# A change to a kernel

A Trainium2 kernel in Tile. Each change is traced through the code before it is run; then its result is given, and at the end why.

## The inputs

From the reference program:

~~~python
kernel_name = 'mk_macaron_d1_jaxref_r2_50e679'
~~~

The reference program's inputs, by name, type and shape:

~~~text
L0_attn_x: float32 [4, 4096, 512]
L0_attn_qkv_w: float32 [1536, 512]
L0_attn_qkv_b: float32 [1536]
L0_attn_rpb: float32 [16, 25]
L0_attn_proj_w: float32 [512, 512]
L0_attn_proj_b: float32 [512]
L0_ffn_weight: float32 [512, 512]
L0_ffn_bias: float32 [512]
~~~

## The kernel

This version passes the check below. Parts that the changes do not touch are left out, as marked.

~~~python
from contextlib import ExitStack
import concourse.bass as bass
import concourse.tile as tile
from concourse import mybir
from concourse.masks import make_identity
from concourse._compat import with_exitstack
F32 = mybir.dt.float32
F16 = mybir.dt.float16
BF16 = mybir.dt.bfloat16
I32 = mybir.dt.int32
F8 = mybir.dt.float8e4
AF = mybir.ActivationFunctionType
ALU = mybir.AluOpType
AX = mybir.AxisListType
PSUM = bass.MemoryType.PSUM
DRAM = bass.MemoryType.DRAM
P = 128
HEADS = 16
NK = 13
NS = NK // 2
QN = 30
KN = QN + NK - 1
QR = 32
KV = 3 * KN
GROUP = 4
GT = GROUP * P
MAXB = 18
PSB = 6
RING = 8 * P
QB = 32
Q_MAX = 7.5
Q_EPS = 1e-30
LN_EPS = 1e-5
F8_SCALE = 64.0
BELOW_ONE = 1.0 - 2.0 ** -24
MASKED = -1e38
XS = 4.0
PS = 1024.0
QO, KO, VO, PO, FO = 0, 512, 1024, 1536, 2048
# ... lines 40 to 52 left out
):
    nc = tc.nc
    n_batch, length, dim = x.shape
    xf = x.rearrange("b l c -> (b l) c")
    of = out.rearrange("b l c -> (b l) c")
    KC = dim // P
    D = dim // HEADS
    NB = dim // QB
    NREL = 2 * NK - 1
    NT = n_batch * length // P
    NG = length // GT
    QSCALE = D ** -0.5
    assert D == QB == 32 and KC == 4 and rpb.shape == (HEADS, NREL) and length % GT == 0
    const = ctx.enter_context(tc.tile_pool(name="const", bufs=1))
    dram = ctx.enter_context(tc.tile_pool(name="dram", bufs=2, space=DRAM))
    ps_m = ctx.enter_context(tc.tile_pool(name="ps_m", bufs=3, space=PSUM))
    ps_s = ctx.enter_context(tc.tile_pool(name="ps_s", bufs=1, space=PSUM))
    ps_v = ctx.enter_context(tc.tile_pool(name="ps_v", bufs=1, space=PSUM))
    xp = ctx.enter_context(tc.tile_pool(name="xp", bufs=23))
    yp = ctx.enter_context(tc.tile_pool(name="yp", bufs=1))
    sm = ctx.enter_context(tc.tile_pool(name="sm", bufs=2))
    q8p = ctx.enter_context(tc.tile_pool(name="q8p", bufs=1))
    hlp = ctx.enter_context(tc.tile_pool(name="hlp", bufs=1))
    xtp = ctx.enter_context(tc.tile_pool(name="xtp", bufs=3))
    x2p = ctx.enter_context(tc.tile_pool(name="x2p", bufs=2))
    vtp = ctx.enter_context(tc.tile_pool(name="vtp", bufs=2))
    ident = const.tile([P, P], F32, name="ident")
    make_identity(nc, ident)
    nudge = const.tile([P, 1], F32, name="nudge")
    nc.gpsimd.memset(nudge, -(2.0 ** -28) * (1 + 2.0 ** -10))
    least = const.tile([P, 2 * NB], F32, name="least")
    nc.vector.memset(least, F8_SCALE * XS * Q_EPS)
    p_scale = const.tile([P, MAXB], F32, name="p_scale")
    nc.vector.memset(p_scale, PS)
    minus_half = const.tile([P, 2], F32, name="minus_half")
    nc.gpsimd.memset(minus_half, -0.5)
    wt = const.tile([P, 2, KC, 5 * dim], F16, name="wt")
    half_ffn_b = const.tile([P, dim], F32, name="half_ffn_b")
    after_b = const.tile([P, dim], F32, name="after_b")
    qk_b = const.tile([P, 2, KC], F32, name="qk_b")
    coef = const.tile([P, 4], F32, name="coef")
    cf, cp, alpha = coef[:, 0:1], coef[:, 1:2], coef[:, 2:3]
    table = const.tile([P, 3, KC, KN], F32, name="table")
    halo = const.tile([P, KC, 2, 2, KN], F16, name="halo")
    def bc(t, n):
        return t.unsqueeze(2).to_broadcast([t.shape[0], t.shape[1], n])
    def blocks(t):
        return t.rearrange("p (n q) -> p n q", q=QB)
    def product(pm, lhs, rhs):
        n = 0
        for a, b in ((0, 1), (1, 0), (0, 0)):
            for c in range(KC):
                nc.tensor.matmul(
                    pm, lhs(a, c), rhs(b, c), start=(n == 0), stop=(n == 3 * KC - 1)
                )
                n += 1
    slots = {}
    def begin(slot, stage, rank=5):
        slots.setdefault(slot, []).append((rank, stage))
    def run_slot(slot):
        for _, stage in sorted(slots.pop(slot, ()), key=lambda e: e[0]):
            for n, rank in stage:
                begin(slot + n, stage, rank)
                break
    xs, ys = {}, {}
    def load(t):
        xs[t] = xp.tile([P, dim], F32, tag="x", name=f"x{t}")
        nc.sync.dma_start(out=xs[t], in_=xf[t * P : (t + 1) * P, :])
    def statistics(t, which, mv):
        st = sm.tile([P, 6], F32, tag=f"st{which}", name=f"st{which}_{t}")
        nc.vector.bn_stats(st, xs[t])
        nc.vector.bn_aggr(mv, st)
    def factors(t, which, mv, n=1):
        rs = sm.tile([P, n], F32, tag=f"rs{which}{n}", name=f"rs{which}_{t}")
        nc.gpsimd.tensor_scalar(
            rs, mv[:, :n, 1], XS ** -2, LN_EPS * XS ** -2, ALU.mult, ALU.add
        )
        nc.gpsimd.tensor_tensor(rs, rs, minus_half[:, :n], ALU.pow)
        nb = sm.tile([P, n], F32, tag=f"nb{which}{n}", name=f"nb{which}_{t}")
        if n == 1:
            nc.gpsimd.tensor_scalar(nb, mv[:, 0, 0:1], rs, -1.0, ALU.mult, ALU.mult)
        else:
            nc.gpsimd.tensor_tensor(nb, mv[:, :n, 0], rs, ALU.mult)
            nc.gpsimd.tensor_scalar(nb, nb, -1.0, None, ALU.mult)
        return rs, nb
    def high(y, hl):
        nc.scalar.copy(hl[:, :, 0, :], y)
    def low(y, hl, dst):
        nc.vector.tensor_tensor(hl[:, :, 1, :], y, hl[:, :, 0, :], ALU.subtract)
        nc.sync.dma_start_transpose(out=dst, in_=hl.rearrange("p u s k -> p (u s k)"))
    together = {}
    def enlist(slot, t, which):
        together.setdefault(slot, ([], []))[0].append((t, which))
    def moments(slot, t, which):
        tiles, mv = together[slot]
        if not mv:
            mv.append(sm.tile([P, 2, 2], F32, tag="mv", bufs=4, name=f"mv{slot}"))
        statistics(t, which, mv[0][:, tiles.index((t, which)), :])
    def quantised_norms(slot):
        tiles, mv = together.pop(slot)
        n = len(tiles)
        rs, nb = factors(slot, "q", mv[0], n)
        yield 1, 1
        spare = tiles[0][0] >= NT - GROUP - 1
        if spare:
            y = xp.tile([P, dim], F32, tag="x", name=f"yq{slot}").unsqueeze(1)
        else:
            y = yp.tile([P, 2, dim], F32, tag="yq", bufs=2, name=f"yq{slot}")[:, :n]
        for u, (t, _) in enumerate(tiles):
            nc.scalar.activation(
                y[:, u], xs[t], AF.Identity, bias=nb[:, u : u + 1], scale=rs[:, u : u + 1]
            )
        yield 1, 1
        yb = y.rearrange("p u (n q) -> p (u n) q", q=QB)
        sc = sm.tile([P, 2 * NB], F32, tag="sc", bufs=4, name=f"sc{slot}")[:, : n * NB]
        nc.vector.tensor_reduce(sc, yb, AX.X, ALU.max, apply_absolute_value=True)
        nc.vector.scalar_tensor_tensor(
            sc, sc, F8_SCALE / Q_MAX, least[:, : n * NB], ALU.mult, ALU.max
        )
        r = sm.tile([P, 2 * NB], F32, tag="r", bufs=4, name=f"r{slot}")[:, : n * NB]
        nc.vector.reciprocal(r, sc)
        yield 1, 1
        nc.gpsimd.tensor_tensor(yb, yb, bc(r, QB), ALU.mult)
        yield 1, 1
        q8 = q8p.tile([P, 2, dim], F8, tag="q8", name=f"q8_{slot}")[:, :n]
        nc.scalar.activation(q8, y, AF.Identity, bias=nudge, saturate=False)
        yield 1, 3
        nc.gpsimd.tensor_tensor(
            yb, q8.rearrange("p u (n q) -> p (u n) q", q=QB), bc(sc, QB), ALU.mult
        )
        yield 1, 3
        if spare:
            hl = xp.tile([P, dim], F32, tag="x", name=f"hlq{slot}").bitcast(F16)
            hl = hl.rearrange("p (u s k) -> p u s k", u=1, s=2)
        else:
            hl = hlp.tile([P, 2, 2, dim], F16, tag="hlq", name=f"hlq{slot}")[:, :n]
        high(y, hl)
        yield 1, 1
        if tiles[0][0] in HELD and tiles[0][1] == "n3":
            xT = xp.tile([P, dim], F32, tag="x", name=f"xT{slot}").bitcast(F16)
            xT = xT.rearrange("p (u s c q) -> p u s c q", u=1, s=2, c=KC)
        else:
            xT = xtp.tile([P, 2, 2, KC, P], F16, tag="xT", name=f"xT{slot}")
        low(y, hl, xT[:, :n].rearrange("p u s c q -> p (u s c) q"))
        for u, (t, _) in enumerate(tiles):
            ys[t] = xT[:, u]
    def ffn(t, which):
        xT = ys.pop(t)
        pm = ps_m.tile([P, dim], F32, tag="mm", name=f"pm{which}_{t}")
        product(
            pm, lambda s, c: xT[:, s, c, :], lambda s, c: wt[:, s, c, FO : FO + dim]
        )
        yield 1, 8
        nc.vector.scalar_tensor_tensor(xs[t], pm, cf, xs[t], ALU.mult, ALU.add)
    def first_half(t):
        yield from ffn(t, "f1")
        yield 1, 2
        mv = sm.tile([P, 1, 2], F32, tag="mvn2", name=f"mvn2_{t}")
        statistics(t, "n2", mv[:, 0, :])
        yield 1, 2
        rs, nb = factors(t, "n2", mv)
        yield 1, 2
        y = yp.tile([P, 1, dim], F32, tag="yn2", bufs=1, name=f"yn2_{t}")
        nc.scalar.activation(y[:, 0], xs[t], AF.Identity, bias=nb, scale=rs)
        hl = hlp.tile([P, 1, 2, dim], F16, tag="hln2", name=f"hln2_{t}")
        high(y, hl)
        yield 2, 2
        g, i = divmod(t, GROUP)
        if i == 0:
            x2[g] = x2p.tile([P, 2, KC, GROUP, P], F16, tag="x2", name=f"x2_{g}")
        low(y, hl, x2[g][:, :, :, i, :].rearrange("p s c q -> p (s c) q"))
    x2 = {}
    v_dram = {}
    def values(t):
        g, i = divmod(t, GROUP)
        b, in_batch = divmod(t * P, length)
        if in_batch == 0:
            v_dram[b] = dram.tile([2, length, dim], F16, tag="vd", name=f"vd{b}")
        xg = x2[g]
        pm = ps_m.tile([P, dim], F32, tag="mm", name=f"pmv_{t}")
        product(pm, lambda s, c: xg[:, s, c, i, :], lambda s, c: wt[:, s, c, VO : VO + dim])
        yield 1, 7
        vt = vtp.tile([P, 2, dim], F16, tag="vt", name=f"vt{t}")
        nc.scalar.copy(vt[:, 0, :], pm)
        nc.vector.tensor_tensor(vt[:, 1, :], pm, vt[:, 0, :], ALU.subtract)
        nc.sync.dma_start(
            out=v_dram[b][:, in_batch : in_batch + P, :].rearrange("s l c -> l s c"), in_=vt
        )
    n_blocks = -(-length // QN)
    def span(j):
        q0 = min(j * QN, length - QN)
        return q0, min(max(q0 - NS, 0), length - KN)
    def kind(j):
        return 1 if j == 0 else 2 if j == n_blocks - 1 else 0
    def late(j):
        return QR - QN if j == n_blocks - 1 else 0
# ... lines 249 to 251 left out
        first = done
# ... lines 253 to 259 left out
    def item_of(m):
        g, c = divmod(m, KC)
        return g // NG, g % NG, c
    def project_qk(m):
        b, g, c = item_of(m)
        xg = x2[b * NG + g]
        t = qkp.tile([P, 2, 2, KN + GT], F16, tag="qk", name=f"qk{m}")
        qk[m] = t
        pms = []
        def project(s):
            pm = ps_m.tile([P, GT], F32, tag="mm", name=f"pmqk{s}_{m}")
            pms.append(pm)
            o = (QO, KO)[s] + c * P
            product(
                pm,
                lambda a, kc: wt[:, a, kc, o : o + P],
                lambda a, kc: xg[:, a, kc].rearrange("p i q -> p (i q)"),
            )
        def put_high(s):
            bias = qk_b[:, s, c : c + 1]
            nc.scalar.activation(t[:, s, 0, KN:], pms[s], AF.Identity, bias=bias)
        def put_low(s):
            bias = qk_b[:, s, c : c + 1]
            nc.vector.scalar_tensor_tensor(
                t[:, s, 1, KN:], pms[s], bias, t[:, s, 0, KN:], ALU.add, ALU.subtract
            )
# ... lines 286 to 301 left out
    def load_stack(b, g, pair):
        j0, j1 = group_blocks[g]
        st = vsp.tile([P, MAXB, 2 * P], F16, tag="vs", name=f"vs{b}_{g}_{pair}")
# ... lines 305 to 322 left out
    def softmax(m):
# ... lines 324 to 327 left out
        ps = ps_s.tile([P, 3, 2, 256], F32, tag="s", name=f"ps{m}")
# ... lines 329 to 340 left out
        def pieces(i, e):
            while i < e:
                u, w = divmod(i, PSB)
                whole = max((e - i) // PSB, 1) if w == 0 else 1
                f = min(e, (u + whole) * PSB)
                yield slice(u, u + whole), slice(w, w + (f - i) // whole)
                i = f
        yield 1, 9
        sf = sfp.tile([P, MAXB, KN], F32, tag="sf", name=f"sf{m}")
        s4 = sf.rearrange("p (u w) k -> p u w k", w=PSB)
        p4 = ps[:, :, :, : PSB * KN].rearrange("p u a (w k) -> p a u w k", k=KN)
        first = 1 if kind(j0) == 1 else 0
# ... lines 353 to 363 left out
        top = sm.tile([P, MAXB], F32, tag="top", name=f"top{m}")
# ... lines 365 to 368 left out
        nc.scalar.activation(s, s, AF.Exp, scale=alpha)
        yield 1, 4
        total = sm.tile([P, MAXB], F32, tag="total", name=f"total{m}")
# ... lines 372 to 383 left out
        pT = ptp.tile([P, MAXB, P], F16, tag="pT", name=f"pT{m}")
        nc.sync.dma_start_transpose(out=pT[:, :n, :], in_=p[:, :n, :].rearrange("p n k -> p (n k)"))
        probs[m] = pT
    def attend(m):
# ... lines 388 to 394 left out
        pv = ps_v.tile([P, 2, 512], F32, tag="v", name=f"pv{m}")
# ... lines 396 to 435 left out
    def project_out(t, slot):
        r = t * P % RING
        pm = ps_m.tile([P, dim], F32, tag="mm", name=f"pmo_{t}")
        product(
            pm, lambda s, c: ring[:, s, c, r : r + P], lambda s, c: wt[:, s, c, PO : PO + dim]
        )
        yield 1, 8
        nc.vector.scalar_tensor_tensor(xs[t], pm, cp, xs[t], ALU.mult, ALU.add)
        moments(slot, t, "n3")
    def second_half(t):
        yield from ffn(t, "f2")
        nc.sync.dma_start(out=of[t * P : (t + 1) * P, :], in_=xs.pop(t))
    EARLY = 3
    STEP = 7
    F1, V, QK, SC, PV, OUT, F2 = 5, 2 * STEP + 6, 5 * STEP + 3, 6 * STEP, 8 * STEP + 3, 13 * STEP + 2, 12
    SOON = 5
    def n1_slot(t):
        if t < EARLY:
            return t - 10
        return t * STEP - 10 if t >= SOON else 4 * (t - EARLY) + 1
    def first_slot(t):
        return t * STEP + F1 if t >= SOON else 3 * t + F1
    def add_bias(t, b):
        nc.gpsimd.tensor_tensor(xs[t], xs[t], b, ALU.add)
    def one(f, *args):
        f(*args)
        return
        yield
    HELD = range(NT - 15, NT - 7)
    LAST = NT - GROUP - 1
    def out_slot(t):
        i = t - LAST
        if i >= 0:
            return (n_items - 1) * STEP + PV + 3 + 2 * i
        if i >= 1 - GROUP:
            return LAST * STEP + PV + 21 + 4 * i
        return t * STEP + OUT
    def second_slot(t):
        i = t - LAST
        if t in HELD:
            return (n_items - 1) * STEP + PV - (16, 13, 10, 6, 5, 4, 3, 2)[t - HELD[0]]
        if i in (-2, -1):
            return out_slot(NT - 1) + 3 + i
        return out_slot(t) + F2
    for t in range(NT):
        k = t * STEP
        begin(k - 18 if t >= SOON else first_slot(0) - 23 + t, one(load, t), 0)
        enlist(n1_slot(t), t, "n1")
        if not 0 < t < EARLY:
            begin(n1_slot(t) - 1, one(moments, n1_slot(t), t, "n1"), 1)
        begin(first_slot(t), first_half(t))
        begin(first_slot(t) + (V - F1 if t >= SOON else 8), values(t))
        begin(first_slot(t), one(add_bias, t, half_ffn_b), 8)
        at = out_slot(t)
        begin(at - 5, one(add_bias, t, after_b), 8)
        enlist(at + 2, t, "n3")
        begin(at, project_out(t, at + 2))
        begin(at + 6 if t < LAST else second_slot(t) - 2, one(add_bias, t, half_ffn_b), 8)
        begin(second_slot(t), second_half(t))
    for slot in together:
# ... lines 496 to 507 left out
    with tc.tile_pool(name="setup", bufs=1) as sp, tc.tile_pool(name="scratch", bufs=2) as scr:
        fw = sp.tile([P, KC, dim], F32, name="fw")
        b12 = sp.tile([3 * KC, P], F32, name="b12")
        rp = sp.tile([HEADS, NREL + 2 * (QR - 1)], F32, name="rp")
        for o in range(KC):
            nc.sync.dma_start(out=fw[:, o, :], in_=ffn_w[o * P : (o + 1) * P, :])
        nc.scalar.dma_start(out=half_ffn_b, in_=ffn_b.partition_broadcast(P))
        nc.scalar.dma_start(out=after_b, in_=proj_b.partition_broadcast(P))
        nc.scalar.dma_start(out=b12, in_=qkv_b.rearrange("(c p) -> c p", p=P))
        nc.gpsimd.memset(rp, 0.0)
        nc.scalar.dma_start(out=rp[:, QR - 1 : QR - 1 + NREL], in_=rpb)
        ctx.enter_context(tc.manual_schedule())
        rows = {}
        sq = sp.tile([P, 5 * KC], F32, name="sq")
        chunks = (8, 9, 10, 11, 0, 4, 1, 5, 2, 6, 3, 7, 12, 13, 14, 15)
        def load_rows(o):
            w, i = (qkv_w, o) if o < 3 * KC else (proj_w, o - 3 * KC)
            rows[o] = xp.tile([P, dim], F32, tag="x", name=f"rows{o}")
            nc.sync.dma_start(out=rows[o], in_=w[i * P : (i + 1) * P, :])
        def square(o):
            src = fw[:, o - 4 * KC, :] if o >= 4 * KC else rows[o]
            junk = scr.tile([P, dim], BF16, tag="junk", name=f"junk{o}")
            nc.scalar.activation(junk, src, AF.Square, accum_out=sq[:, o : o + 1])
        for o in range(4 * KC, 5 * KC):
            square(o)
        top5 = sp.tile([P, 5], F32, name="top5")
        up = sp.tile([P, 5], F32, name="up")
        down = sp.tile([P, 5], F32, name="down")
        def powers(lo, hi):
            w = hi - lo
            nc.vector.tensor_reduce(
                top5[:, lo:hi], sq[:, lo * KC : hi * KC].rearrange("p (m c) -> p m c", c=KC),
                AX.X, ALU.max,
            )
            ptn = ps_m.tile([P, 512], F32, tag="mm", name=f"ptn{lo}")
            nc.tensor.transpose(ptn[:w, :P], top5[:, lo:hi], ident)
            ones_w = sp.tile([w, P], F32, name=f"ones{lo}")
            nc.gpsimd.memset(ones_w, 1.0)
            yield 1, 9
            most = sp.tile([w, 1], F32, name=f"most{lo}")
            nc.vector.tensor_reduce(most, ptn[:w, :P], AX.X, ALU.max)
            diag = sp.tile([w, w], F32, name=f"diag{lo}")
            nc.vector.tensor_scalar(diag, ident[:w, :w], most, 2.0, ALU.mult, ALU.mult)
            pb = ps_m.tile([P, 512], F32, tag="mm", name=f"pb{lo}")
            nc.tensor.matmul(pb[:, :w], ones_w, diag, start=True, stop=True)
            yield 1, 9
            e = sp.tile([P, w], I32, name=f"e{lo}")
            nc.vector.tensor_copy(e.bitcast(F32), pb[:, :w])
            nc.vector.tensor_scalar(e, e, 23, None, ALU.logical_shift_right)
            nc.vector.tensor_scalar(e, e, 131, None, ALU.add)
            nc.vector.tensor_scalar(e, e, 1, None, ALU.logical_shift_right)
            nc.vector.tensor_scalar(e, e, 97, None, ALU.max)
            u, d = up[:, lo:hi].bitcast(I32), down[:, lo:hi].bitcast(I32)
            nc.vector.tensor_scalar(u, e, -1, 264, ALU.mult, ALU.add)
            nc.vector.tensor_scalar(u, u, 23, None, ALU.logical_shift_left)
            nc.vector.tensor_scalar(d, e, -10, None, ALU.add)
            nc.vector.tensor_scalar(d, d, 23, None, ALU.logical_shift_left)
        def put_weights(o, hl):
            return nc.sync.dma_start_transpose(
                out=wt.rearrange("p s c o -> p (s c) o")[:, :, o * P : (o + 1) * P],
                in_=hl.rearrange("p s k -> p (s k)"),
            )
        def small(name):
            return sp.tile([P, KC * NB], F32, name=name)
        w_abs, w_sc, w_hi, w_lo, w_r = (
            small(s) for s in ("w_abs", "w_sc", "w_hi", "w_lo", "w_r")
        )
        def split_scale():
            nc.vector.tensor_scalar(
                w_hi.bitcast(I32), w_sc.bitcast(I32), -4096, None, ALU.bitwise_and
            )
            nc.vector.tensor_tensor(w_lo, w_sc, w_hi, ALU.subtract)
        for o in range(KC):
            nc.vector.tensor_reduce(
                w_abs[:, o * NB : (o + 1) * NB], blocks(fw[:, o, :]), AX.X, ALU.max,
                apply_absolute_value=True,
            )
        first = min(slots)
        for slot in range(first, n1_slot(1)):
            run_slot(slot)
        for o in chunks:
            load_rows(o)
        ffn_power = powers(4, 5)
        next(ffn_power)
        nc.scalar.activation(half_ffn_b, half_ffn_b, AF.Copy, scale=0.5)
        norms = {t: quantised_norms(n1_slot(t)) for t in range(EARLY)}
        def step(g, n=1):
            for _ in range(n):
                next(g, None)
        step(norms[0])
        nc.vector.tensor_scalar(w_sc, w_abs, 1.0 / Q_MAX, None, ALU.mult)
        split_scale()
        next(ffn_power)
        ptb = ps_m.tile([P, 512], F32, tag="mm", name="ptb")
        nc.tensor.transpose(ptb[:, : 3 * KC], b12, ident[: 3 * KC, : 3 * KC])
        bT = sp.tile([P, 3 * KC], F32, name="bT")
        nc.vector.tensor_copy(bT, ptb[:, : 3 * KC])
        b2 = sp.tile([P, 3 * KC], F32, name="b2")
        nc.vector.scalar_tensor_tensor(b2, bT, 2.0 ** -8, bT, ALU.mult, ALU.mult)
        step(norms[0])
        nc.vector.scalar_tensor_tensor(w_abs, w_hi, -Q_MAX, w_abs, ALU.mult, ALU.add)
        nc.vector.scalar_tensor_tensor(w_abs, w_lo, -Q_MAX, w_abs, ALU.mult, ALU.add)
        nc.vector.scalar_tensor_tensor(w_sc, w_abs, 1.0 / Q_MAX, w_sc, ALU.mult, ALU.add)
        nc.vector.tensor_scalar(w_sc, w_sc, Q_EPS, None, ALU.max)
        nc.vector.reciprocal(w_r, w_sc)
        split_scale()
        step(norms[0])
        for _ in ffn_power:
            pass
        w_back = small("w_back")
        nc.vector.tensor_scalar(w_back, w_sc, up[:, 4:5], F8_SCALE, ALU.mult, ALU.mult)
        nc.vector.tensor_scalar(cf, down[:, 4:5], 0.5 / XS, None, ALU.mult)
        def large(name, o, dt=F32):
            return scr.tile([P, NB, QB], dt, tag=name, name=f"{name}{o}")
        def quantise(o):
            fwb = blocks(fw[:, o, :])
            def per(t):
                return bc(t[:, o * NB : (o + 1) * NB], QB)
            qh, q0, u = large("wqh_", o, F16), large("wq0_", o), large("wu_", o)
            nc.vector.tensor_tensor(qh, fwb, per(w_r), ALU.mult)
            yield
            for b in (w_hi, w_lo):
                nc.vector.tensor_tensor(u, qh, per(b), ALU.mult)
                yield
                nc.vector.tensor_tensor(fwb, fwb, u, ALU.subtract)
                yield
            nc.vector.tensor_tensor(q0, fwb, per(w_r), ALU.mult)
            yield
            nc.vector.tensor_tensor(q0, q0, qh, ALU.add)
            yield
            q0f = q0.rearrange("p n q -> p (n q)")
            nc.vector.scalar_tensor_tensor(q0f, q0f, BELOW_ONE, q0f, ALU.mult, ALU.min)
            yield
            qi = q0f.bitcast(I32)
            nc.vector.tensor_scalar(qi, qi, 1, None, ALU.bitwise_or)
            w8 = large("w8_", o, F8)
            nc.scalar.activation(
                w8.rearrange("p n q -> p (n q)"), q0f, AF.Copy, scale=1.0 / F8_SCALE,
                saturate=False,
            )
            yield
            nc.vector.tensor_tensor(fwb, w8, per(w_back), ALU.mult)
            hl = scr.tile([P, 2, dim], F16, tag="whl", bufs=4, name=f"whlf{o}")
            nc.scalar.copy(hl[:, 0, :], fw[:, o, :])
            yield
            nc.vector.tensor_tensor(hl[:, 1, :], fw[:, o, :], hl[:, 0, :], ALU.subtract)
            put_weights(4 * KC + o, hl)
        ready = [quantise(o) for o in range(KC)]
        def both(o, n):
            for _ in range(n):
                step(ready[o])
                step(ready[o + 1])
        step(norms[0])
        both(0, 4)
        step(norms[0])
        for o in chunks[:4]:
            square(o)
        moments(n1_slot(1), 1, "n1")
        both(0, 2)
        step(norms[0])
        step(norms[1], 2)
        both(0, 3)
        step(norms[0])
        moments(n1_slot(2), 2, "n1")
        both(0, 1)
        for o in chunks[4:8]:
            square(o)
        step(norms[0])
        both(2, 2)
        both(0, 1)
        for o in chunks[8:12]:
            square(o)
        step(norms[1], 2)
        both(2, 2)
        step(norms[1])
        step(norms[2], 2)
        both(2, 2)
        step(norms[1])
        for o in chunks[12:]:
            square(o)
        both(2, 3)
        step(norms[2])
        both(2, 1)
        step(norms[1])
        both(2, 1)
        step(norms[1])
        step(norms[2], 5)
        nc.vector.tensor_tensor(sq[:, : 3 * KC], sq[:, : 3 * KC], b2, ALU.add)
        def put_scaled(o):
            s = up[:, o // KC : o // KC + 1]
            hl = scr.tile([P, 2, dim], F16, tag="whl", bufs=4, name=f"whl{o}")
            nc.scalar.activation(hl[:, 0, :], rows[o], AF.Copy, scale=s)
            yield 1, 9
            nc.vector.scalar_tensor_tensor(
                hl[:, 1, :], rows[o], s, hl[:, 0, :], ALU.mult, ALU.subtract
            )
            put_weights(o, hl)
        su, sd = up, down
        tab = sp.tile([P, 1], F32, name="tab")
        vb = sp.tile([P, KC], F32, name="vb")
        def scales():
            yield from powers(0, 4)
            nc.vector.tensor_scalar(cp, sd[:, 2:3], sd[:, 3:4], 1.0 / XS, ALU.mult, ALU.mult)
            nc.vector.tensor_scalar(
                alpha, sd[:, 0:1], sd[:, 1:2], QSCALE * XS ** -2, ALU.mult, ALU.mult
            )
            nc.vector.tensor_scalar(
                tab, su[:, 0:1], su[:, 1:2], XS ** 2 / QSCALE, ALU.mult, ALU.mult
            )
            for s in (0, 1):
                nc.vector.tensor_scalar(
                    qk_b[:, s, :], bT[:, s * KC : (s + 1) * KC], su[:, s : s + 1], XS,
                    ALU.mult, ALU.mult,
                )
            nc.vector.tensor_scalar(
                vb, bT[:, 2 * KC :], su[:, 2:3], XS, ALU.mult, ALU.mult
            )
        def attention_bias():
            vbx = sp.tile([P, 2, KC, P], F16, name="vbx")
            nc.scalar.copy(vbx[:, 0], bc(vb, P))
            nc.vector.tensor_tensor(vbx[:, 1], bc(vb, P), vbx[:, 0], ALU.subtract)
            yield 3, 9
            pmb = ps_m.tile([P, dim], F32, tag="mm", name="pmb")
            product(pmb, lambda s, c: vbx[:, s, c, :], lambda s, c: wt[:, s, c, PO : PO + dim])
            yield 1, 9
            nc.vector.scalar_tensor_tensor(after_b, pmb, cp, after_b, ALU.mult, ALU.add)
        W = NREL + 2 * (QR - 1)
        rd = dram.tile([HEADS, QR, W], F32, tag="rd", name="rd")
        nc.sync.dma_start(out=rd, in_=rp.unsqueeze(1).to_broadcast([HEADS, QR, W]))
        shifted = sp.tile([P, KC, KN + NK - 1], F32, name="shifted")
# ... lines 738 to 745 left out
        mask = sp.tile([QR, 3, KN], F32, name="mask")
        nc.gpsimd.memset(mask, 0.0)
        def keep(k, lo, hi, base, key, query):
            nc.gpsimd.affine_select(
                mask[:, k, lo:hi], mask[:, k, lo:hi], pattern=[[key, hi - lo]],
                compare_op=ALU.is_ge, fill=MASKED, base=base + key * lo, channel_multiplier=query,
            )
# ... lines 753 to 759 left out
        masks = sp.tile([P, 3, KN], F32, name="masks")
        for h in range(4):
            nc.sync.dma_start(out=masks[h * QR : (h + 1) * QR], in_=mask)
        def put_table():
            for k, at in enumerate((NS, NK - 1, skip)):
                nc.vector.scalar_tensor_tensor(
                    table[:, k], shifted[:, :, at : at + KN], tab[:P],
                    masks[:, k : k + 1, :].to_broadcast([P, KC, KN]), ALU.mult, ALU.add,
                )
        begin(0, scales(), 9)
        for slot, o in zip((3, 4, 5, 6, 12, 15, 18, 20, 22, 24, 26, 28, 29, 30, 31, 32), chunks):
            begin(slot, put_scaled(o), 9)
        begin(33, attention_bias(), 9)
        begin(26, one(put_table), 9)
        slot = first
        while slot < QK:
            run_slot(slot)
            slot += 1
    att = ctx.enter_context(tc.tile_pool(name="att", bufs=1))
    qkp = ctx.enter_context(tc.tile_pool(name="qkp", bufs=2))
    sfp = ctx.enter_context(tc.tile_pool(name="sfp", bufs=2))
    ptp = ctx.enter_context(tc.tile_pool(name="ptp", bufs=2))
    vsp = ctx.enter_context(tc.tile_pool(name="vsp", bufs=2))
    ring = att.tile([P, 2, KC, RING], F16, name="ring")
    p_tile = att.tile([P, MAXB, P], F16, name="p")
# ... lines 785 to 788 left out
_INS = [
# ... lines 790 to 792 left out
def kernel(**inputs):
# ... lines 794 to 798 left out
    for name in _INS:
        a = _np.ascontiguousarray(inputs[name])
        arrays[f"in_{name}_dram"] = a
        args.append(
            nc.dram_tensor(
# ... lines 804 to 807 left out
    args.append(nc.dram_tensor("out_dram", shape, F32, kind="ExternalOutput").ap())
# ... lines 809 to 813 left out
~~~

## The check

Each version is built for the chip and then run in the instruction-level simulator with its race detector on. The run must end, and the outputs must be finite and agree with the reference within bounds. A version can fail by a data race, a semaphore race, a deadlock, NaN or inf, wrong values, a read of memory that it has not written, or a refusal by the build. The simulator fills memory that was never written with NaN and refuses most reads of bytes that still belong to an earlier tile. Tile gives a tile its slot at its first write; tiles of one tag take their slots in the order in which the code first writes them, while other ready work may be reordered; a deadlock over slots is found when the kernel is built.

## Change 1, to the kernel above

~~~diff
--- before.py
+++ after.py
@@ -151,6 +151,7 @@
     def quantised_norms(slot):
         tiles, mv = together.pop(slot)
         n = len(tiles)
+        mult = nc.vector if slot in N1[:2] else nc.gpsimd
         rs, nb = factors(slot, "q", mv[0], n)
         yield 1, 1
         spare = tiles[0][0] >= NT - GROUP - 1
@@ -172,16 +173,16 @@
         r = sm.tile([P, 2 * NB], F32, tag="r", bufs=4, name=f"r{slot}")[:, : n * NB]
         nc.vector.reciprocal(r, sc)
         yield 1, 1
-        nc.gpsimd.tensor_tensor(yb, yb, bc(r, QB), ALU.mult)
+        mult.tensor_tensor(yb, yb, bc(r, QB), ALU.mult)
         yield 1, 1
         q8 = q8p.tile([P, 2, dim], F8, tag="q8", name=f"q8_{slot}")[:, :n]
         nc.scalar.activation(q8, y, AF.Identity, bias=nudge, saturate=False)
         yield 1, 3
-        nc.gpsimd.tensor_tensor(
+        mult.tensor_tensor(
             yb, q8.rearrange("p u (n q) -> p (u n) q", q=QB), bc(sc, QB), ALU.mult
         )
         yield 1, 3
-        if spare:
+        if spare or slot in (N1[1], N1[4]):
             hl = xp.tile([P, dim], F32, tag="x", name=f"hlq{slot}").bitcast(F16)
             hl = hl.rearrange("p (u s k) -> p u s k", u=1, s=2)
         else:
@@ -196,25 +197,43 @@
         low(y, hl, xT[:, :n].rearrange("p u s c q -> p (u s c) q"))
         for u, (t, _) in enumerate(tiles):
             ys[t] = xT[:, u]
-    def ffn(t, which):
+    begun = {}
+    def begin_ffn(t):
+        xT, n = ys[t], dim // 2
+        pm = ps_m.tile([P, dim], F32, tag="mm", name=f"pmf1_{t}")
+        product(pm[:, :n], lambda s, c: xT[:, s, c, :], lambda s, c: wt[:, s, c, FO : FO + n])
+        begun[t] = pm, n
+    def ffn(t, which, wait=1):
         xT = ys.pop(t)
-        pm = ps_m.tile([P, dim], F32, tag="mm", name=f"pm{which}_{t}")
+        if which == "f1" and t in begun:
+            pm, n = begun.pop(t)
+        else:
+            pm, n = ps_m.tile([P, dim], F32, tag="mm", name=f"pm{which}_{t}"), 0
         product(
-            pm, lambda s, c: xT[:, s, c, :], lambda s, c: wt[:, s, c, FO : FO + dim]
+            pm[:, n:], lambda s, c: xT[:, s, c, :], lambda s, c: wt[:, s, c, FO + n : FO + dim]
         )
-        yield 1, 8
+        yield wait, 8
         nc.vector.scalar_tensor_tensor(xs[t], pm, cf, xs[t], ALU.mult, ALU.add)
     def first_half(t):
-        yield from ffn(t, "f1")
-        yield 1, 2
+        soon = t < SOON
+        yield from ffn(t, "f1", (2 if t in begun else 3) if soon else 1)
+        if not soon:
+            yield 1, 2
         mv = sm.tile([P, 1, 2], F32, tag="mvn2", name=f"mvn2_{t}")
         statistics(t, "n2", mv[:, 0, :])
-        yield 1, 2
+        if not soon:
+            yield 1, 2
         rs, nb = factors(t, "n2", mv)
-        yield 1, 2
-        y = yp.tile([P, 1, dim], F32, tag="yn2", bufs=1, name=f"yn2_{t}")
+        yield 3 if soon else 1, 2
+        spare = soon and t % 2 == 1
+        if spare:
+            y = xp.tile([P, 1, dim], F32, tag="x", name=f"yn2_{t}")
+            hl = xp.tile([P, 1, dim], F32, tag="x", name=f"hln2_{t}").bitcast(F16)
+            hl = hl.rearrange("p u (s k) -> p u s k", s=2)
+        else:
+            y = yp.tile([P, 1, dim], F32, tag="yn2", bufs=1, name=f"yn2_{t}")
+            hl = hlp.tile([P, 1, 2, dim], F16, tag="hln2", name=f"hln2_{t}")
         nc.scalar.activation(y[:, 0], xs[t], AF.Identity, bias=nb, scale=rs)
-        hl = hlp.tile([P, 1, 2, dim], F16, tag="hln2", name=f"hln2_{t}")
         high(y, hl)
         yield 2, 2
         g, i = divmod(t, GROUP)
@@ -448,13 +467,12 @@
     EARLY = 3
     STEP = 7
     F1, V, QK, SC, PV, OUT, F2 = 5, 2 * STEP + 6, 5 * STEP + 3, 6 * STEP, 8 * STEP + 3, 13 * STEP + 2, 12
-    SOON = 5
+    N1, FIRST, VALUES = (-3, -2, -1, 6, 9, 17), (5, 6, 11, 20, 23, 30), (17, 21, 25, 33)
+    SOON = len(FIRST)
     def n1_slot(t):
-        if t < EARLY:
-            return t - 10
-        return t * STEP - 10 if t >= SOON else 4 * (t - EARLY) + 1
+        return N1[t] if t < SOON else t * STEP - 10
     def first_slot(t):
-        return t * STEP + F1 if t >= SOON else 3 * t + F1
+        return FIRST[t] if t < SOON else t * STEP + F1
     def add_bias(t, b):
         nc.gpsimd.tensor_tensor(xs[t], xs[t], b, ALU.add)
     def one(f, *args):
@@ -479,12 +497,13 @@
         return out_slot(t) + F2
     for t in range(NT):
         k = t * STEP
-        begin(k - 18 if t >= SOON else first_slot(0) - 23 + t, one(load, t), 0)
+        if t >= SOON - 1:
+            begin(max(k - 18, 5) if t >= SOON else 5, one(load, t), 0)
         enlist(n1_slot(t), t, "n1")
-        if not 0 < t < EARLY:
+        if t >= EARLY:
             begin(n1_slot(t) - 1, one(moments, n1_slot(t), t, "n1"), 1)
         begin(first_slot(t), first_half(t))
-        begin(first_slot(t) + (V - F1 if t >= SOON else 8), values(t))
+        begin(VALUES[t] if t < len(VALUES) else k + V, values(t))
         begin(first_slot(t), one(add_bias, t, half_ffn_b), 8)
         at = out_slot(t)
         begin(at - 5, one(add_bias, t, after_b), 8)
@@ -517,22 +536,25 @@
         nc.gpsimd.memset(rp, 0.0)
         nc.scalar.dma_start(out=rp[:, QR - 1 : QR - 1 + NREL], in_=rpb)
         ctx.enter_context(tc.manual_schedule())
+        def run(g, n=1):
+            for _ in range(n):
+                next(g, None)
         rows = {}
         sq = sp.tile([P, 5 * KC], F32, name="sq")
         chunks = (8, 9, 10, 11, 0, 4, 1, 5, 2, 6, 3, 7, 12, 13, 14, 15)
+        early = chunks[:6]
         def load_rows(o):
             w, i = (qkv_w, o) if o < 3 * KC else (proj_w, o - 3 * KC)
             rows[o] = xp.tile([P, dim], F32, tag="x", name=f"rows{o}")
             nc.sync.dma_start(out=rows[o], in_=w[i * P : (i + 1) * P, :])
-        def square(o):
-            src = fw[:, o - 4 * KC, :] if o >= 4 * KC else rows[o]
-            junk = scr.tile([P, dim], BF16, tag="junk", name=f"junk{o}")
-            nc.scalar.activation(junk, src, AF.Square, accum_out=sq[:, o : o + 1])
-        for o in range(4 * KC, 5 * KC):
-            square(o)
+        def squares(*which):
+            for o in which:
+                src = fw[:, o - 4 * KC, :] if o >= 4 * KC else rows[o]
+                junk = scr.tile([P, dim], BF16, tag="junk", name=f"junk{o}")
+                nc.scalar.activation(junk, src, AF.Square, accum_out=sq[:, o : o + 1])
         top5 = sp.tile([P, 5], F32, name="top5")
-        up = sp.tile([P, 5], F32, name="up")
-        down = sp.tile([P, 5], F32, name="down")
+        up = const.tile([P, 5], F32, name="up")
+        down = const.tile([P, 5], F32, name="down")
         def powers(lo, hi):
             w = hi - lo
             nc.vector.tensor_reduce(
@@ -543,25 +565,34 @@
             nc.tensor.transpose(ptn[:w, :P], top5[:, lo:hi], ident)
             ones_w = sp.tile([w, P], F32, name=f"ones{lo}")
             nc.gpsimd.memset(ones_w, 1.0)
-            yield 1, 9
+            yield
             most = sp.tile([w, 1], F32, name=f"most{lo}")
             nc.vector.tensor_reduce(most, ptn[:w, :P], AX.X, ALU.max)
+            yield
             diag = sp.tile([w, w], F32, name=f"diag{lo}")
             nc.vector.tensor_scalar(diag, ident[:w, :w], most, 2.0, ALU.mult, ALU.mult)
             pb = ps_m.tile([P, 512], F32, tag="mm", name=f"pb{lo}")
             nc.tensor.matmul(pb[:, :w], ones_w, diag, start=True, stop=True)
-            yield 1, 9
+            yield
             e = sp.tile([P, w], I32, name=f"e{lo}")
+            u, d = up[:, lo:hi].bitcast(I32), down[:, lo:hi].bitcast(I32)
             nc.vector.tensor_copy(e.bitcast(F32), pb[:, :w])
-            nc.vector.tensor_scalar(e, e, 23, None, ALU.logical_shift_right)
-            nc.vector.tensor_scalar(e, e, 131, None, ALU.add)
-            nc.vector.tensor_scalar(e, e, 1, None, ALU.logical_shift_right)
-            nc.vector.tensor_scalar(e, e, 97, None, ALU.max)
-            u, d = up[:, lo:hi].bitcast(I32), down[:, lo:hi].bitcast(I32)
-            nc.vector.tensor_scalar(u, e, -1, 264, ALU.mult, ALU.add)
-            nc.vector.tensor_scalar(u, u, 23, None, ALU.logical_shift_left)
-            nc.vector.tensor_scalar(d, e, -10, None, ALU.add)
-            nc.vector.tensor_scalar(d, d, 23, None, ALU.logical_shift_left)
+            yield
+            for dst, src, a, b, op0, op1 in (
+                (e, e, 23, None, ALU.logical_shift_right, None),
+                (e, e, 131, None, ALU.add, None),
+                (e, e, 1, None, ALU.logical_shift_right, None),
+                (e, e, 97, None, ALU.max, None),
+                (u, e, -1, 264, ALU.mult, ALU.add),
+                (d, e, -10, None, ALU.add, None),
+                (u, u, 23, None, ALU.logical_shift_left, None),
+                (d, d, 23, None, ALU.logical_shift_left, None),
+            ):
+                if op1 is None:
+                    nc.vector.tensor_scalar(dst, src, a, b, op0)
+                else:
+                    nc.vector.tensor_scalar(dst, src, a, b, op0, op1)
+                yield
         def put_weights(o, hl):
             return nc.sync.dma_start_transpose(
                 out=wt.rearrange("p s c o -> p (s c) o")[:, :, o * P : (o + 1) * P],
@@ -569,54 +600,59 @@
             )
         def small(name):
             return sp.tile([P, KC * NB], F32, name=name)
-        w_abs, w_sc, w_hi, w_lo, w_r = (
-            small(s) for s in ("w_abs", "w_sc", "w_hi", "w_lo", "w_r")
+        w_abs, w_sc, w_hi, w_lo, w_r, w_back = (
+            small(s) for s in ("w_abs", "w_sc", "w_hi", "w_lo", "w_r", "w_back")
         )
-        def split_scale():
-            nc.vector.tensor_scalar(
-                w_hi.bitcast(I32), w_sc.bitcast(I32), -4096, None, ALU.bitwise_and
-            )
-            nc.vector.tensor_tensor(w_lo, w_sc, w_hi, ALU.subtract)
-        for o in range(KC):
+        def largest(o):
             nc.vector.tensor_reduce(
                 w_abs[:, o * NB : (o + 1) * NB], blocks(fw[:, o, :]), AX.X, ALU.max,
                 apply_absolute_value=True,
             )
-        first = min(slots)
-        for slot in range(first, n1_slot(1)):
-            run_slot(slot)
-        for o in chunks:
-            load_rows(o)
-        ffn_power = powers(4, 5)
-        next(ffn_power)
-        nc.scalar.activation(half_ffn_b, half_ffn_b, AF.Copy, scale=0.5)
-        norms = {t: quantised_norms(n1_slot(t)) for t in range(EARLY)}
-        def step(g, n=1):
-            for _ in range(n):
-                next(g, None)
-        step(norms[0])
-        nc.vector.tensor_scalar(w_sc, w_abs, 1.0 / Q_MAX, None, ALU.mult)
-        split_scale()
-        next(ffn_power)
-        ptb = ps_m.tile([P, 512], F32, tag="mm", name="ptb")
-        nc.tensor.transpose(ptb[:, : 3 * KC], b12, ident[: 3 * KC, : 3 * KC])
+        def w_scales(o):
+            a, s, h, l, r = (t[:, o * NB : (o + 2) * NB] for t in (w_abs, w_sc, w_hi, w_lo, w_r))
+            def split():
+                nc.vector.tensor_scalar(
+                    h.bitcast(I32), s.bitcast(I32), -4096, None, ALU.bitwise_and
+                )
+                yield
+                nc.vector.tensor_tensor(l, s, h, ALU.subtract)
+                yield
+            nc.vector.tensor_scalar(s, a, 1.0 / Q_MAX, None, ALU.mult)
+            yield
+            yield from split()
+            nc.vector.scalar_tensor_tensor(a, h, -Q_MAX, a, ALU.mult, ALU.add)
+            yield
+            nc.vector.scalar_tensor_tensor(a, l, -Q_MAX, a, ALU.mult, ALU.add)
+            yield
+            nc.vector.scalar_tensor_tensor(s, a, 1.0 / Q_MAX, s, ALU.mult, ALU.add)
+            yield
+            nc.vector.tensor_scalar(s, s, Q_EPS, None, ALU.max)
+            yield
+            nc.vector.reciprocal(r, s)
+            yield
+            yield from split()
         bT = sp.tile([P, 3 * KC], F32, name="bT")
-        nc.vector.tensor_copy(bT, ptb[:, : 3 * KC])
         b2 = sp.tile([P, 3 * KC], F32, name="b2")
-        nc.vector.scalar_tensor_tensor(b2, bT, 2.0 ** -8, bT, ALU.mult, ALU.mult)
-        step(norms[0])
-        nc.vector.scalar_tensor_tensor(w_abs, w_hi, -Q_MAX, w_abs, ALU.mult, ALU.add)
-        nc.vector.scalar_tensor_tensor(w_abs, w_lo, -Q_MAX, w_abs, ALU.mult, ALU.add)
-        nc.vector.scalar_tensor_tensor(w_sc, w_abs, 1.0 / Q_MAX, w_sc, ALU.mult, ALU.add)
-        nc.vector.tensor_scalar(w_sc, w_sc, Q_EPS, None, ALU.max)
-        nc.vector.reciprocal(w_r, w_sc)
-        split_scale()
-        step(norms[0])
-        for _ in ffn_power:
-            pass
-        w_back = small("w_back")
-        nc.vector.tensor_scalar(w_back, w_sc, up[:, 4:5], F8_SCALE, ALU.mult, ALU.mult)
-        nc.vector.tensor_scalar(cf, down[:, 4:5], 0.5 / XS, None, ALU.mult)
+        def between():
+            yield from ffn_power
+            nc.vector.tensor_scalar(
+                w_back[:, : 2 * NB], w_sc[:, : 2 * NB], up[:, 4:5], F8_SCALE, ALU.mult, ALU.mult
+            )
+            yield
+            nc.vector.tensor_scalar(cf, down[:, 4:5], 0.5 / XS, None, ALU.mult)
+            yield
+            yield from scales23
+            nc.vector.tensor_scalar(
+                w_back[:, 2 * NB :], w_sc[:, 2 * NB :], up[:, 4:5], F8_SCALE, ALU.mult, ALU.mult
+            )
+            yield
+            ptb = ps_m.tile([P, 512], F32, tag="mm", name="ptb")
+            nc.tensor.transpose(ptb[:, : 3 * KC], b12, ident[: 3 * KC, : 3 * KC])
+            yield
+            nc.vector.tensor_copy(bT, ptb[:, : 3 * KC])
+            yield
+            nc.vector.scalar_tensor_tensor(b2, bT, 2.0 ** -8, bT, ALU.mult, ALU.mult)
+            yield
         def large(name, o, dt=F32):
             return scr.tile([P, NB, QB], dt, tag=name, name=f"{name}{o}")
         def quantise(o):
@@ -647,90 +683,36 @@
             )
             yield
             nc.vector.tensor_tensor(fwb, w8, per(w_back), ALU.mult)
-            hl = scr.tile([P, 2, dim], F16, tag="whl", bufs=4, name=f"whlf{o}")
-            nc.scalar.copy(hl[:, 0, :], fw[:, o, :])
-            yield
-            nc.vector.tensor_tensor(hl[:, 1, :], fw[:, o, :], hl[:, 0, :], ALU.subtract)
-            put_weights(4 * KC + o, hl)
+            if o < 2:
+                pt = ps_m.tile([P, KC, P], F32, tag="mm", name=f"ptw{o}")
+            elif o == 2:
+                pt = ps_s.tile([P, 3, 2, 256], F32, tag="s", name=f"ptw{o}")
+                pt = pt[:, 0].rearrange("p a (c q) -> p (a c) q", q=P)
+            else:
+                pt = ps_v.tile([P, 2, 512], F32, tag="v", name=f"ptw{o}")
+                pt = pt[:, 0].rearrange("p (c q) -> p c q", q=P)
+            for c in range(KC):
+                nc.tensor.transpose(pt[:, c, :], fw[:, o, c * P : (c + 1) * P], ident)
+            h, l = (wt[:, s, :, FO + o * P : FO + (o + 1) * P] for s in (0, 1))
+            nc.scalar.copy(h, pt)
+            yield
+            nc.vector.tensor_tensor(l, pt, h, ALU.subtract)
+            yield
         ready = [quantise(o) for o in range(KC)]
-        def both(o, n):
+        def both(o, n=1):
             for _ in range(n):
-                step(ready[o])
-                step(ready[o + 1])
-        step(norms[0])
-        both(0, 4)
-        step(norms[0])
-        for o in chunks[:4]:
-            square(o)
-        moments(n1_slot(1), 1, "n1")
-        both(0, 2)
-        step(norms[0])
-        step(norms[1], 2)
-        both(0, 3)
-        step(norms[0])
-        moments(n1_slot(2), 2, "n1")
-        both(0, 1)
-        for o in chunks[4:8]:
-            square(o)
-        step(norms[0])
-        both(2, 2)
-        both(0, 1)
-        for o in chunks[8:12]:
-            square(o)
-        step(norms[1], 2)
-        both(2, 2)
-        step(norms[1])
-        step(norms[2], 2)
-        both(2, 2)
-        step(norms[1])
-        for o in chunks[12:]:
-            square(o)
-        both(2, 3)
-        step(norms[2])
-        both(2, 1)
-        step(norms[1])
-        both(2, 1)
-        step(norms[1])
-        step(norms[2], 5)
-        nc.vector.tensor_tensor(sq[:, : 3 * KC], sq[:, : 3 * KC], b2, ALU.add)
-        def put_scaled(o):
-            s = up[:, o // KC : o // KC + 1]
-            hl = scr.tile([P, 2, dim], F16, tag="whl", bufs=4, name=f"whl{o}")
-            nc.scalar.activation(hl[:, 0, :], rows[o], AF.Copy, scale=s)
-            yield 1, 9
-            nc.vector.scalar_tensor_tensor(
-                hl[:, 1, :], rows[o], s, hl[:, 0, :], ALU.mult, ALU.subtract
-            )
-            put_weights(o, hl)
-        su, sd = up, down
-        tab = sp.tile([P, 1], F32, name="tab")
-        vb = sp.tile([P, KC], F32, name="vb")
-        def scales():
-            yield from powers(0, 4)
-            nc.vector.tensor_scalar(cp, sd[:, 2:3], sd[:, 3:4], 1.0 / XS, ALU.mult, ALU.mult)
-            nc.vector.tensor_scalar(
-                alpha, sd[:, 0:1], sd[:, 1:2], QSCALE * XS ** -2, ALU.mult, ALU.mult
-            )
-            nc.vector.tensor_scalar(
-                tab, su[:, 0:1], su[:, 1:2], XS ** 2 / QSCALE, ALU.mult, ALU.mult
-            )
-            for s in (0, 1):
-                nc.vector.tensor_scalar(
-                    qk_b[:, s, :], bT[:, s * KC : (s + 1) * KC], su[:, s : s + 1], XS,
-                    ALU.mult, ALU.mult,
-                )
-            nc.vector.tensor_scalar(
-                vb, bT[:, 2 * KC :], su[:, 2:3], XS, ALU.mult, ALU.mult
-            )
-        def attention_bias():
-            vbx = sp.tile([P, 2, KC, P], F16, name="vbx")
-            nc.scalar.copy(vbx[:, 0], bc(vb, P))
-            nc.vector.tensor_tensor(vbx[:, 1], bc(vb, P), vbx[:, 0], ALU.subtract)
-            yield 3, 9
-            pmb = ps_m.tile([P, dim], F32, tag="mm", name="pmb")
-            product(pmb, lambda s, c: vbx[:, s, c, :], lambda s, c: wt[:, s, c, PO : PO + dim])
-            yield 1, 9
-            nc.vector.scalar_tensor_tensor(after_b, pmb, cp, after_b, ALU.mult, ALU.add)
+                run(ready[o])
+                run(small_ones)
+                run(ready[o + 1])
+                run(small_ones)
+        norms = {t: quantised_norms(n1_slot(t)) for t in range(EARLY)}
+        load(0)
+        load(1)
+        load(2)
+        for o in chunks:
+            load_rows(o)
+        load(3)
+        load(4)
         W = NREL + 2 * (QR - 1)
         rd = dram.tile([HEADS, QR, W], F32, tag="rd", name="rd")
         nc.sync.dma_start(out=rd, in_=rp.unsqueeze(1).to_broadcast([HEADS, QR, W]))
@@ -760,18 +742,138 @@
         masks = sp.tile([P, 3, KN], F32, name="masks")
         for h in range(4):
             nc.sync.dma_start(out=masks[h * QR : (h + 1) * QR], in_=mask)
+        scales01, scales23 = w_scales(0), w_scales(2)
+        ffn_power = powers(4, 5)
+        small_ones = between()
+        squares(*range(4 * KC, 5 * KC))
+        nc.scalar.activation(half_ffn_b, half_ffn_b, AF.Copy, scale=0.5)
+        largest(0)
+        largest(1)
+        run(scales01)
+        largest(2)
+        run(scales01, 2)
+        largest(3)
+        run(scales01)
+        moments(n1_slot(0), 0, "n1")
+        run(norms[0], 2)
+        run(scales01)
+        run(small_ones)
+        run(scales01, 3)
+        run(small_ones)
+        run(scales01, 2)
+        both(0, 2)
+        squares(*chunks[:4])
+        run(norms[0])
+        both(0, 2)
+        run(norms[0])
+        both(0)
+        moments(n1_slot(1), 1, "n1")
+        run(norms[1])
+        both(0, 2)
+        run(norms[1])
+        run(norms[0])
+        squares(*chunks[4:6])
+        both(0)
+        run(norms[0])
+        both(0)
+        run(norms[0])
+        both(2)
+        for _ in scales23:
+            pass
+        both(0)
+        run(norms[1])
+        run(norms[0])
+        squares(*chunks[6:8])
+        both(2)
+        both(0)
+        both(2)
+        run(norms[1])
+        both(2)
+        run(norms[1])
+        squares(*chunks[8:11])
+        both(2)
+        run(norms[1])
+        both(2)
+        begin_ffn(0)
+        moments(n1_slot(2), 2, "n1")
+        run(norms[2])
+        run(norms[1])
+        squares(*chunks[11:14])
+        both(2)
+        run(norms[2])
+        run(norms[1])
+        begin_ffn(1)
+        squares(*chunks[14:])
+        both(2)
+        both(2)
+        run(norms[2])
+        both(2)
+        nc.vector.tensor_tensor(sq[:, : 3 * KC], sq[:, : 3 * KC], b2, ALU.add)
+        qkv_powers = powers(0, 4)
+        run(qkv_powers)
+        run(norms[2], 2)
+        run(qkv_powers)
+        both(2)
+        for _ in small_ones:
+            pass
+        def put_scaled(o):
+            s = up[:, o // KC : o // KC + 1]
+            if o in early:
+                hl = scr.tile([P, 2, dim], F16, tag="whl", bufs=4, name=f"whl{o}")
+            else:
+                hl = xp.tile([P, dim], F32, tag="x", name=f"whl{o}").bitcast(F16)
+                hl = hl.rearrange("p (s k) -> p s k", s=2)
+            nc.scalar.activation(hl[:, 0, :], rows[o], AF.Copy, scale=s)
+            yield 1, 9
+            nc.vector.scalar_tensor_tensor(
+                hl[:, 1, :], rows[o], s, hl[:, 0, :], ALU.mult, ALU.subtract
+            )
+            put_weights(o, hl)
+        su, sd = up, down
+        tab = sp.tile([P, 1], F32, name="tab")
+        vb = const.tile([P, KC], F32, name="vb")
+        def scales():
+            for _ in qkv_powers:
+                pass
+            yield 1, 4
+            nc.vector.tensor_scalar(cp, sd[:, 2:3], sd[:, 3:4], 1.0 / XS, ALU.mult, ALU.mult)
+            nc.vector.tensor_scalar(
+                alpha, sd[:, 0:1], sd[:, 1:2], QSCALE * XS ** -2, ALU.mult, ALU.mult
+            )
+            nc.vector.tensor_scalar(
+                tab, su[:, 0:1], su[:, 1:2], XS ** 2 / QSCALE, ALU.mult, ALU.mult
+            )
+            for s in (0, 1):
+                nc.vector.tensor_scalar(
+                    qk_b[:, s, :], bT[:, s * KC : (s + 1) * KC], su[:, s : s + 1], XS,
+                    ALU.mult, ALU.mult,
+                )
+            nc.vector.tensor_scalar(
+                vb, bT[:, 2 * KC :], su[:, 2:3], XS, ALU.mult, ALU.mult
+            )
+        def attention_bias():
+            vbx = xp.tile([P, dim], F32, tag="x", name="vbx").bitcast(F16)
+            vbx = vbx.rearrange("p (s c q) -> p s c q", s=2, c=KC)
+            nc.scalar.copy(vbx[:, 0], bc(vb, P))
+            nc.vector.tensor_tensor(vbx[:, 1], bc(vb, P), vbx[:, 0], ALU.subtract)
+            yield 3, 9
+            pmb = ps_m.tile([P, dim], F32, tag="mm", name="pmb")
+            product(pmb, lambda s, c: vbx[:, s, c, :], lambda s, c: wt[:, s, c, PO : PO + dim])
+            yield 1, 9
+            nc.vector.scalar_tensor_tensor(after_b, pmb, cp, after_b, ALU.mult, ALU.add)
         def put_table():
             for k, at in enumerate((NS, NK - 1, skip)):
                 nc.vector.scalar_tensor_tensor(
                     table[:, k], shifted[:, :, at : at + KN], tab[:P],
                     masks[:, k : k + 1, :].to_broadcast([P, KC, KN]), ALU.mult, ALU.add,
                 )
-        begin(0, scales(), 9)
-        for slot, o in zip((3, 4, 5, 6, 12, 15, 18, 20, 22, 24, 26, 28, 29, 30, 31, 32), chunks):
+        begin(5, scales(), 0)
+        begin(6, norms[2], 1)
+        for slot, o in zip((6, 7, 8, 9, 15, 18, 32, 34, 42, 44, 49, 51, 56, 60, 64, 67), chunks):
             begin(slot, put_scaled(o), 9)
-        begin(33, attention_bias(), 9)
-        begin(26, one(put_table), 9)
-        slot = first
+        begin(70, attention_bias(), 9)
+        begin(31, one(put_table), 9)
+        slot = min(slots)
         while slot < QK:
             run_slot(slot)
             slot += 1
~~~

### Trace

**Step 1. The hunks, in order.**
- `quantised_norms`: the engine of two multiplies becomes `mult`; `hl` of slots N1[1] and N1[4] moves from tag `hlq` to tag `x` (xp, 23 slots).
- `begin_ffn`/`ffn`: the product is split into columns 0:256 and 256:512 of one ps_m tile, with new waits.
- `first_half`: new waits; odd t < SOON takes `y` and `hl` from tag `x`.
- Slot constants N1, FIRST, VALUES; SOON becomes 6.
- The loads of tiles 0 to 4 move into the setup code, and tile 5 is loaded at slot 5.
- Setup: `squares` is a batch; `up`, `down`, `vb` move to `const`; `powers` yields after each operation.
- `w_scales(0)` and `w_scales(2)` replace one pass over all of `w_sc`, `w_hi`, `w_lo`, `w_r`; `between()` strings small operations together.
- `quantise` uses TensorE transposes through ps_m, ps_s and ps_v in place of the DMA transpose.
- A new interleaving; `put_scaled` at slots 6 to 67, with tag `x` for ten of the sixteen; `attention_bias` at slot 70.

**Step 2. Do the norm generators finish before their readers?** There are seven yields, so eight runs. `norms[0]` receives 2+1+1+1+1+1+1 = 8 before `begin_ffn(0)`. `norms[1]` receives its eighth just before `begin_ffn(1)`. `norms[2]` receives five, then `begin(6, norms[2], 1)` gives runs at slots 6, 7 and 8. `first_half(2)` starts at slot 11. The order holds.

**Step 3. Can tag `x` run out of 23 slots?** Tiles 0 to 4 and sixteen `rows` make 21. The `hlq` tile of slot -2 makes 22 and is last read by `low`. Tile 5 at slot 5 makes 22 again. Rows are done with at slots 7, 8, 9 and 10, leaving 18. At slot 11, `yn2_1` and `hln2_1` make 20. At slot 26 the count is 17+2 = 19; at slot 38 it is nine tiles plus eight rows, 17. From slot 68 no row remains. Peak 22 of 23 closes the question.

**Step 4. Is a setup tile used after its pool closes at slot QK = 38?** `put_scaled` runs to slot 68, but only `early` chunks (slots 6 to 18) use `scr`; the others read `rows` in xp and `up` in const. `attention_bias` reads `vb` and `cp`, both in const. `put_table` uses `tab`, `shifted` and `masks` at slot 31. None outlives its pool.

**Step 5. Are weights present in time?** V chunks are put at slots 7 to 10, while `values(0)` begins at 17. Chunks 0 and 4 are put at 16 and 19, before QK = 38. The calls that place `project_qk` are left out, so the later chunks cannot be matched to exact slots.

**Step 6. Does the split product damage PSUM?** `begin_ffn` closes its group on columns 0:256 before `ffn` starts one on 256:512 in the same bank. The Trainium skill's page on PSUM says `first_mm` clears bits and not data; the first group is complete, so its sums stay.

**Step 7. Does w_scales(0) finish before quantise(0) and quantise(1)?** Its yields are: 1 scaling, 2 and 3 split, 4 and 5 residuals, 6 correction, 7 maximum, 8 `nc.vector.reciprocal(r, s)`, 9 and 10 split. The runs are 1+2+1+1+3+2 = 10 before `both(0, 2)`. The slice `[:, o * NB : (o + 2) * NB]` with o=0 covers columns 0:32 of the 64. All of `w_r`, `w_hi` and `w_lo` for o=0,1 are in place.

**Step 8. Does w_scales(2) reach its reciprocal before quantise(2)?** `scales23` is advanced only through `between()`, and by the later `for _ in scales23`. The steps of `between()` must be counted.
- `ffn_power` yields after `ptn`, `most`, `pb` and the copy, then eight times in the loop: runs 1 to 12.
- Run 13 is the first `w_back`, run 14 is `cf`, and run 15 is scales23's first step.

The calls before the first `both(2)` are:
- two explicit `run(small_ones)`: 2
- `both(0, 2)`, four more: 6
- `both(0, 2)`: 10
- `both(0)`: 12
- `both(0, 2)`: 16
- `both(0)`: 18
- `both(0)`: 20

So scales23 has done 20 - 14 = 6 steps, ending with the correction of `s`. Neither the maximum (7) nor the reciprocal (8) has been issued.

**Step 9. What does that first both(2) read?** It starts with `run(ready[2])`, whose first instruction is `nc.vector.tensor_tensor(qh, fwb, per(w_r), ALU.mult)`. With o=2, `per` takes `w_r[:, 32:48]`. Run 21 of small_ones then emits the maximum, `run(ready[3])` reads `w_r[:, 48:64]`, and only run 22 emits the reciprocal that writes `r`. The loop `for _ in scales23: pass` stands after this `both(2)`.

**Step 10. Could another line have written those columns?** `w_r` comes from `small("w_r")` in `sp`, bufs=1. Its writers are the reciprocals in `w_scales`; the one with o=0 covers columns 0:32 only. The old code wrote the entire tile by `nc.vector.reciprocal(w_r, w_sc)`, which is removed. Both the reader and the later writer are on VectorE, in traced order under `manual_schedule`. Tile cannot order a read behind a write traced after it; it records the pair as write after read. Columns 32:64 therefore hold never-written bytes, NaN in the simulator.

**Step 11. Remaining places, briefly.** `ready[0]` reaches step 10 after run 13 has written its `w_back`. `pt0`, `pt1` and `ptb` make three ps_m tiles, exactly the pool. `ready[2]` finishes its eleven steps before slot 5. The transposes are F32 in and F32 out, with 512 columns in one bank.

**Step 12. Weighing.** Slots, pools and PSUM counts close. The one fault is certain on every schedule: quantise(2) and quantise(3) read `w_r[:, 32:64]` before any instruction writes it. The forecast is a failure by reading unwritten memory; NaN is the nearest alternative label.

Verdict before the run: it reads memory that it has not written, or goes out of bounds (chance of passing: 4 in 100).

### Result

The version read memory that it had not written, or went out of bounds.

~~~text
RuntimeError: Attempt to read data for sbuf tensor w_r_141 (id: 29) accessed memory that's uninitialized
~~~

## Trying a fix

Steps 8 to 10 of the trace found this fault. The `w_r_141` of the message is `w_r`: after 20 runs of `small_ones`, `scales23` has done six steps, so the first `both(2)` reads columns 32:64 before the reciprocal. The drain of `scales23` must precede that call.

~~~diff
--- before.py
+++ after.py
@@ -778,7 +778,7 @@
         both(0)
         run(norms[0])
-        both(2)
         for _ in scales23:
             pass
+        both(2)
         both(0)
         run(norms[1])
~~~

The drain now emits the reciprocal and both split operations before `ready[2]` and `ready[3]` start. `between()` then finds `scales23` exhausted and goes on to the second `w_back` at run 21, `ptb` at 22, `bT` at 23 and `b2` at 24. `ptb` now comes before `ptw0` and `ptw1`, and three ps_m slots suffice. A second fault in left-out lines or late slots, which the early stop hid, remains the main risk. Chance of passing: 80 in 100.

The patched version passed the check.

The run confirms that the drain placed before `both(2)` closes the fault in the simulator; the patched version was not run on a chip. It cures the order and gives up the first `both(2)`'s interleaving with steps 7 and 8 of `scales23`. "The drain of `scales23` must precede that call" is too strong: two further `run(small_ones)` before it would also issue the reciprocal in time.

## Why change 1 failed

The deciding rule comes from the code and the simulator's account of unwritten memory: a read emitted before its writer gets nothing from it, and dependency tracking does not reverse program order. Before the change, `nc.vector.reciprocal(w_r, w_sc)` wrote the whole tile before any quantising. A chip (not run) has the fault too: by the code's order it would form `qh` from leftover SBUF bytes. The later steps of `quantise` subtract `qh` times `w_hi` and `w_lo`, multiply by the `w_r` written by then, and add `qh` back. How wrong the weights in `wt` come out therefore depends on the leftover bytes: a small finite `qh` largely cancels, while a very large value, inf or NaN does not.

The trace in hindsight. The forecast was right, and steps 8 to 10 decided it; the recount agrees.

Step 3 is false at "at slot 38 it is nine tiles plus eight rows, 17": `first_half(5)` starts at 30, takes `yn2_5` and `hln2_5` from tag `x` at 36 and reads both in `low` at 38, so it is 19. Its peak was not counted for the last tiles.

Step 11 is right that `ptw0`, `ptw1` and `ptb` (its "`pt0`, `pt1` and `ptb`") just fill the three ps_m slots, but it is incomplete: the setup also takes `ptn4` and `pb4` before them and `pmf1_0`, `pmf1_1`, `ptn0` and `pb0` after them, and it does not check those.

Step 1 is loose at "`powers` yields after each operation": the reduce, transpose and memset share the first yield, and `diag` and its matmul share the third. Step 8 counts these yields correctly.

Step 5 left `project_qk`'s slots open; the pass of the patched version settles it for the simulator.

To carry over. When a whole-tile computation is split into generators advanced by hand, count the advances made before each consumer's first step that reads its result and check that the producer's writing step, for those columns, is already among them.
